# A change to a kernel

A Trainium2 kernel in raw Bass. Each change is traced through the code before it is run; then its result is given, and at the end why.

## The inputs

From the reference program:

~~~python
kernel_name = 'mk_adaln_d2_jaxref_r8_d1f6f8'
~~~

The reference program's inputs, by name, type and shape:

~~~text
L0_attn_x: float32 [16, 512, 128]
L0_attn_in_proj_w: float32 [128, 512]
L0_attn_conv_w: float32 [4, 1, 256]
L0_attn_conv_b: float32 [256]
L0_attn_x_proj_w: float32 [256, 48]
L0_attn_dt_proj_w: float32 [16, 256]
L0_attn_dt_proj_b: float32 [256]
L0_attn_A_log: float32 [256, 16]
L0_attn_D: float32 [256]
L0_attn_out_proj_w: float32 [256, 128]
L0_ffn_gate_w: float32 [8, 128]
L0_ffn_w1: float32 [8, 128, 512]
L0_ffn_b1: float32 [8, 512]
L0_ffn_w2: float32 [8, 512, 128]
L0_ffn_b2: float32 [8, 128]
L0_c: float32 [16, 128]
L0_wmod: float32 [128, 768]
L1_attn_Wq: float32 [128, 16, 64]
L1_attn_Wk: float32 [128, 16, 64]
L1_attn_Wv: float32 [128, 16, 64]
L1_attn_Wo: float32 [16, 64, 128]
L1_attn_proj: float32 [64, 64]
L1_attn_W1: float32 [128, 512]
L1_attn_b1: float32 [512]
L1_attn_W2: float32 [512, 128]
L1_attn_b2: float32 [128]
L1_attn_ln1_g: float32 [128]
L1_attn_ln1_b: float32 [128]
L1_attn_ln2_g: float32 [128]
L1_attn_ln2_b: float32 [128]
L1_ffn_gate_w: float32 [16, 128]
L1_ffn_w1: float32 [16, 64, 128]
L1_ffn_w2: float32 [16, 128, 64]
L1_ffn_sfc1: float32 [256, 128]
L1_ffn_sfc2: float32 [256, 128]
L1_ffn_sfc3: float32 [128, 256]
L1_c: float32 [16, 128]
L1_wmod: float32 [128, 768]
~~~

## The kernel

This version passes the check below. Parts that the changes do not touch are left out, as marked.

~~~python
from contextlib import ExitStack
import concourse.bass as bass
from concourse import mybir
F32 = mybir.dt.float32
F32R = mybir.dt.float32r
BF16 = mybir.dt.bfloat16
U32 = mybir.dt.uint32
ALU = mybir.AluOpType
ACT = mybir.ActivationFunctionType
AX = mybir.AxisListType
RMAX = bass.bass_isa.ReduceOp.max
P = 128
NB, T, D = 16, 512, 128
J = T // P
# ... lines 15 to 41 left out
KEEP, KEEP_N = columns([("ident", P), ("iota", E1), ("wv", HD)])
ONCE, ONCE_N = columns([("wmod0", 6 * D), ("wmod1", 6 * D), ("c0", NB), ("c1", NB),
# ... lines 44 to 54 left out
        self.sem, self.per = sem, per
    def __call__(self, batch, n):
        return self.sem, batch * self.per + n
class Chain:
    def __init__(self, eng, signal):
        self.eng, self.step_of, self.n, self.batch = eng, signal, 0, None
# ... lines 61 to 63 left out
    def step(self, ins):
        self.n += 1
        ins.then_inc(self.step_of.sem, 1)
        self.eng.wait_ge(*self.step_of(self.batch, self.n))
# ... lines 68 to 77 left out
def hold(eng, passed):
    eng.sem_inc(passed, 1)
def norm_dve(dve, ln, src, it, passed):
    norm_stats(dve, ln, src, it, passed)
    norm_apply(dve, ln, src, it)
def norm_stats(dve, ln, src, it, passed):
# ... lines 84 to 88 left out
    hold(dve, passed)
# ... lines 90 to 92 left out
def norm_apply(dve, ln, src, it):
    dve.wait_ge(*ln.rstd(it, 1))
    for j in range(J):
        last = dve.tensor_scalar(ln.xh[:, j, :], src[:, j, :], ln.mv[:, j, 0:1], ln.rs[:, j:j + 1],
                                 ALU.subtract, ALU.mult)
    last.then_inc(ln.xhat.sem, 1)
def norm_pool(pool, ln, half, it, passed):
    pool.wait_ge(*ln.stats(it, 1))
    hold(pool, passed)
# ... lines 102 to 104 left out
def norm_pe(pe, ln, ps, ident, it):
    pe.wait_ge(*ln.xhat(it, 1))
    for j in range(J):
        last = pe.transpose(ps[:, j * P:(j + 1) * P], ln.xh[:, j, :], ident)
# ... lines 109 to 113 left out
def mid(ap, n):
    return ap.unsqueeze(1).to_broadcast([ap.shape[0], n, ap.shape[1]])
def inner(ap, m):
    return ap.unsqueeze(2).to_broadcast([ap.shape[0], ap.shape[1], m])
def adaln_depth2(nc, x, keep, once, one, up1, two, pick16, pickd, out):
    ctx = ExitStack()
    with ctx:
        held = []
        def sem(name):
            held.append(nc.alloc_semaphore(name=name))
# ... lines 124 to 136 left out
        gate_rows = nc.dram_tensor("gate_rows", (4, NB, D), F32, kind="Internal").ap()
        pq_dram = nc.dram_tensor("pq_dram", (P, HD), F32, kind="Internal").ap()
        x2_dram = nc.dram_tensor("x2_dram", (NB, P, J * D), F32, kind="Internal").ap()
        h3_dram = nc.dram_tensor("h3_dram", (NB, P, T), F32, kind="Internal").ap()
        kv_dram = nc.dram_tensor("kv_dram", (NB, P, PR * VW + 1), F32, kind="Internal").ap()
        kept = sbuf(ctx)
        keep_sb = kept("keep_sb", [P, KEEP_N])
        ident, iota, wv = (keep_sb[:, KEEP[n][0]:KEEP[n][0] + KEEP[n][1]] for n in ("ident", "iota", "wv"))
        modc = kept("modc", [P, 2, NB, 4])
# ... lines 146 to 154 left out
        with ExitStack() as part:
# ... lines 156 to 161 left out
            sc = sb("sc", [P, 2 * NB])
            gr_s = sb("gr_s", [NB, T])
            gr_m = sb("gr_m", [NB, T])
            gr = sb("gr", [NB, T])
# ... lines 166 to 168 left out
            with nc.Block() as block:
# ... lines 170 to 185 left out
                def _(act):
                    act.wait_ge(w_in, 32)
                    act.activation(sc[:, :], W("c0", 0, 2 * NB), ACT.Silu).then_inc(c_ready, 1)
# ... lines 189 to 193 left out
                def _(pe):
# ... lines 195 to 202 left out
                    for l in range(2):
                        for k, col in enumerate((0, 1, 3, 4)):
                            at = (l * 4 + k) * NB
                            last = pe.matmul(banks[6][:, at:at + NB], W(f"wmod{l}", col * D, (col + 1) * D),
                                             sc[:, l * NB:(l + 1) * NB], start=True, stop=True)
                    last.then_inc(mods, 1)
                    for l in range(2):
                        for k, col in enumerate((2, 5)):
                            at = (l * 2 + k) * D
                            last = pe.matmul(banks[7][0:NB, at:at + D], sc[:, l * NB:(l + 1) * NB],
# ... lines 213 to 215 left out
                def _(dve):
                    dve.wait_ge(mods, 1)
                    ps = banks[6][:, 0:2 * 4 * NB].rearrange("p (l k b) -> p l b k", l=2, k=4)
# ... lines 219 to 223 left out
                    gp = banks[7][0:NB, :]
                    dve.tensor_scalar(gr_s[:, :], gp, 0.0, 2.0, ALU.is_ge, ALU.mult).then_inc(chain_s, 1)
                    dve.tensor_scalar(gr_m[:, :], gp, -1.0, None, ALU.mult).then_inc(chain_s, 1)
# ... lines 227 to 231 left out
                    dve.scalar_tensor_tensor(gr[:, :], gr_s[:, :], -1.0, gr_m[:, :], ALU.add, ALU.mult)\
                       .then_inc(gr_ready, 1)
            end_part()
        with ExitStack() as part:
# ... lines 236 to 298 left out
            bmx = sb("bmx", [P, 1])
            cb = sb("cb", [P, 1])
            ncb = sb("ncb", [P, 1])
            Ek = sb("Ek", [P, J, HD])
            V = sb("V", [P, J, PR, VW])
            w_in, a_exp, a_neg, init, passed, w_high, w_low = (
# ... lines 305 to 309 left out
            (in_done, xraw, zsilu, conv, xc_ok, xdbl, dtr_ok, s_hi, s_mid, s_rem, s_remb, s_lo, dtps, dtabs, dtexp,
             dtln, dtmax, dt_ok, dtx_ok, acc0, bb, cbc, dec_ok, u_ok, scan, z_ok, accum, yz_ok, oproj, ao_ok,
             x1_ok, chainA) = (sig(n, p) for n, p in (
                 ("in_done", 4), ("xraw", 2), ("zsilu", 2), ("conv", 2), ("xc_ok", 1), ("xdbl", 1), ("dtr_ok", 1),
                 ("s_hi", 1), ("s_mid", 1), ("s_rem", 1), ("s_remb", 1), ("s_lo", 1), ("dtps", 2), ("dtabs", 2),
                 ("dtexp", 1), ("dtln", 1), ("dtmax", 2), ("dt_ok", 1), ("dtx_ok", 1), ("acc0", 1), ("bb", NS),
# ... lines 316 to 327 stand in the diff
            UPS = {2: (0, 1), 3: (2, 3), 4: (4, 5), 5: (6, 7), 6: (8, 9), 7: (10, 11), 8: (12, 13), 9: (14, 15)}
            DOWNS = {3: 0, 4: 1, 5: 2, 6: 3, 7: 4, 8: 5, 9: 6, 10: 7}
# ... lines 330 to 336 stand in the diff
            GATE = {4: 0, 5: 1}
            NORM1, TURN, SILU = 5, 6, 11
            XIN = {7: 0, 8: 1}
            CONV = {8: 0, 9: 1}
            uses = {n: [] for n in range(2, 7)}
# ... lines 342 to 344 left out
            for n, entry in enumerate(ring):
                uses[2 + n % 3].append(entry)
            for e in range(E0):
                uses[5 + e % 2].append((f"down{e}", prod_ok, e + 1))
            keys = [(f"{name}{m}", done, m + 1) for m in range(2 * J)
                    for name, done in (("k", sq_ok), ("d", ush), ("v", vc))]
            for n, entry in enumerate(keys):
# ... lines 352 to 357 stand in the diff
            def free1(pe, name, b):
                entries = uses[bank_of[name]]
                n = [entry[0] for entry in entries].index(name)
                if n > 0:
                    _, done, count = entries[n - 1]
                    pe.wait_ge(*done(b, count))
                elif not isinstance(b, int) or b > 0:
# ... lines 365 to 384 stand in the diff
                        if a is not None:
                            sp.wait_ge(*ao_ok(a, 0))
                            sp.dma_start(ga[:, :], gate_rows[0, a].partition_broadcast(P)).then_inc(ga_in.sem, 16)
                        if b is not None:
                            sp.wait_ge(*x2_ok(b, 0))
                            sp.dma_start(gb[:, :], gate_rows[1, b].partition_broadcast(P)).then_inc(gb_in.sem, 16)
                            sp.wait_ge(*x2_ok(b, 1))
                            sp.dma_start(x2_dram[b], x2[:, :, :].rearrange("p j d -> p (j d)"))\
                              .then_inc(x2_out.sem, 16)
                        if a is not None:
                            sp.dma_start(x1[:, :, :], x_v[a]).then_inc(r_in.sem, 16)
                        if b is not None:
                            sp.wait_ge(*L3.out(b, 1))
                            sp.dma_start(h3_dram[b], hT3[:, :]).then_inc(h3_out.sem, 16)
                    sweep(sp, step)
                    sp.wait_ge(*x2_out(NB, 0))
                    sp.wait_ge(*h3_out(NB, 0))
                    sp.wait_ge(*kv_out(NB, 0))
                staged = Ek[:, :, :].rearrange("p j n -> p (j n)")
                @block.scalar
                def _(act):
# ... lines 406 to 461 left out
                    def modulate2(b):
                        act.wait_ge(*L2.turned(b, 1))
                        act.wait_ge(*up(b, 0))
                        act.activation(hT2[:, :], bank1("turn2"), ACT.Identity, scale=modc[:, 0, b, 3:4],
# ... lines 466 to 468 left out
                    def gate_exp(b):
                        act.wait_ge(*lshift(b, 1))
                        act.activation(ex[:, :, :], lm[:, :, :], ACT.Exp).then_inc(lexp.sem, 1)
                    def keep_gates(b):
                        act.wait_ge(*gturn(b, 1))
                        act.wait_ge(*b2ps(b, 0))
                        act.activation(gT[:, :], bank1("gates")[:, 0:P], ACT.Copy).then_inc(gT_ok.sem, 1)
                    def relu(n, b):
# ... lines 477 to 479 left out
                        act.activation(hid[:, e % 2, f, :], bank1(f"up{n}"), ACT.Relu,
                                       bias=b1c[:, n:n + 1]).then_inc(hid_ok.sem, 1)
                    def modulate3(b):
                        act.wait_ge(*L3.turned(b, 1))
                        act.wait_ge(*vps(b, 0))
                        act.wait_ge(*h3_out(b, 0))
                        act.activation(hT3[:, :], bank1("turn3"), ACT.Identity, scale=modc[:, 1, b, 1:2],
                                       bias=modc[:, 1, b, 0:1]).then_inc(L3.out.sem, 1)
                    def key_tile(m, b):
                        j, s = divmod(m, 2)
                        act.wait_ge(*kps(b, m + 1))
                        act.wait_ge(*ssum(b, m - 1 if m >= 2 else 0))
                        if m < 2:
                            act.wait_ge(*kv_out(b, 0))
                        act.activation(sq[:, m % 2, :], bank1(f"k{m}"), ACT.Square).then_inc(sq_ok.sem, 1)
                        act.wait_ge(*vps(b, m + 1))
                        act.wait_ge(*kv(b, 0))
                        act.activation(V[:, j, 4 * s:4 * s + 4, 0:P],
                                       bank1(f"v{m}").rearrange("p (r d) -> p r d", r=4),
                                       ACT.Copy).then_inc(vc.sem, 1)
                    def key_exp(j, b):
                        act.wait_ge(*ncb_ok(b, 1))
                        act.wait_ge(*ush(b, 2 * J))
                        act.activation(Ek[:, j, :], Ek[:, j, :], ACT.Exp, bias=ncb[:, 0:1]).then_inc(kf.sem, 1)
                    def keep_sums(b):
                        act.wait_ge(*kv(b, 1))
                        act.wait_ge(*ssum(b, 2 * J))
                        act.wait_ge(*kv_out(b, 0))
                        for n, (first, count) in enumerate(((0, 3), (3, 3), (6, 2))):
                            act.activation(kvs[:, first * VW:(first + count) * VW],
                                           banks[5 + n][:, 0:count * VW], ACT.Copy).then_inc(kvs_ok.sem, 1)
# ... lines 511 to 524 stand in the diff
                                    key_tile(m, b)
                            if a is not None and slot + 1 <= NS - 1:
                                decay(slot + 1, a)
                            if b is not None and slot == NORM2:
                                modulate2(b)
                            if b is not None and slot == NORM3:
                                modulate3(b)
                            if n is not None and slot == NS:
                                split_x(n)
                            if b is not None:
                                for m in KEYS.get(slot, ())[1:]:
                                    key_tile(m, b)
                            if a is not None and slot in GATE:
                                silu_z(GATE[slot], a)
                            if n is not None:
                                if slot == TURN:
                                    modulate1(n)
                                if slot in XIN:
                                    keep_x(XIN[slot], n)
                                if slot == SILU:
                                    silu_x(n)
                        if n is not None:
                            round_rest(n)
                            magnitude(0, n)
                            magnitude(1, n)
                            softplus(n)
                        if b is not None:
                            for j in range(J):
                                key_exp(j, b)
# ... lines 554 to 560 stand in the diff
                def _(pool):
                    pool.memset(xpad[:, :, 0:PAD], 0.0).then_inc(init, 1)
                    pool.memset(V[:, :, :, P:VW], 1.0).then_inc(init, 1)
# ... lines 564 to 578 left out
                    def second_residual(b):
                        pool.wait_ge(*fadd(b, E0))
                        pool.wait_ge(*gb_in(b, 16))
                        pool.tensor_tensor(facc[:, :, :], facc[:, :, :], mid(gb[:, :], J), ALU.mult)\
                            .then_inc(x2m.sem, 1)
                        pool.wait_ge(*x2m(b, 1))
                        pool.wait_ge(*x2_out(b, 0))
# ... lines 586 to 606 stand in the diff
                                    add_expert(PRODS[slot], b)
                                if slot == max(PRODS):
                                    second_residual(b)
                                if slot == NORM3:
                                    norm_pool(pool, L3, half, b, passed)
                            if n is not None and slot == NORM1:
                                norm_pool(pool, L1, half, n, passed)
                            if a is not None and slot > 0:
                                add_state(slot - 1, a)
                        if a is not None:
                            norm_pool(pool, L2, half, a, passed)
                        if b is not None:
                            largest_key(b)
                    sweep(pool, step)
                @block.tensor
                def _(pe):
                    pe.wait_ge(w_in, 48)
                    pe.wait_ge(w_low, E0)
                    def turn1(a, n):
                        if a is not None:
                            pe.wait_ge(*zsilu(a, G))
                        norm_pe(pe, L1, banks[7], ident, n)
# ... lines 629 to 649 left out
                    def spread(k, which, a):
# ... lines 651 to 657 left out
                        pe.matmul(banks[which][:, :], pick_sb[:, at:at + 1].to_broadcast([96, P]), S[0:96, :],
                                  start=True, stop=True).then_inc((cbc if which else bb).sem, 1)
                    def out_proj(a):
                        free1(pe, "oproj", a)
                        pe.wait_ge(*yz_ok(a, 1))
                        for j in range(J):
                            for g in range(G):
                                last = pe.matmul(bank1("oproj")[:, j * D:(j + 1) * D], yz[:, g, j * P:(j + 1) * P],
                                                 outw[:, g, :], start=(g == 0), stop=(g == G - 1))
                        last.then_inc(oproj.sem, 1)
                    def turn2(a):
                        free1(pe, "turn2", a)
                        norm_pe(pe, L2, banks[bank_of["turn2"]], ident, a)
                    def gate_logits(a, b):
                        pe.wait_ge(*kvs_ok(b, 0))
# ... lines 673 to 679 left out
                    def turn_gates(b):
                        pe.wait_ge(*gw(b, 1))
                        free1(pe, "gates", b)
                        pe.transpose(bank1("gates")[:, 0:P], gp[:, :, :].rearrange("p j e -> p (j e)"),
                                     ident).then_inc(gturn.sem, 1)
# ... lines 685 to 688 left out
                    def ups(q, b):
                        for n in range(2 * q, 2 * q + 2):
                            e, f = divmod(n, FC)
                            free1(pe, f"up{n}", b)
                            first = e * FF + f * P
                            split_product(pe, bank1(f"up{n}"), (w1_high[:, first:first + P],
                                                                w1_low[:, first:first + P]),
                                          (hT2h[:, :], hT2l[:, :])).then_inc(up.sem, 1)
                    def downs(e, b):
                        pe.wait_ge(*hid_ok(b, FC * (e + 1)))
                        free1(pe, f"down{e}", b)
                        for j in range(J):
                            for f in range(FC):
                                last = pe.matmul(bank1(f"down{e}")[:, j * D:(j + 1) * D],
# ... lines 703 to 705 left out
                    def turn3(b):
                        free1(pe, "turn3", b)
                        norm_pe(pe, L3, banks[bank_of["turn3"]], ident, b)
                    def key_tile(m, b):
                        j, s = divmod(m, 2)
                        if m == 0:
                            pe.wait_ge(*L3.out(b, 1))
                        for name, w, done in (("k", wk, kps), ("d", pk[:, :], dps), ("v", wv, vps)):
# ... lines 714 to 719 stand in the diff
                            free1(pe, "kv1", b)
                            pe.wait_ge(*facc0(b, 1))
                            if a is not None:
                                pe.wait_ge(*zsilu(a, G))
                            if n is not None:
                                pe.wait_ge(*xraw(n, G))
                            pe.wait_ge(*vc(b, 2 * J))
                        pe.wait_ge(*kf(b, j + 1))
                        for pr in range(PR):
                            at = (pr % 3) * VW
                            last = pe.matmul(banks[5 + pr // 3][:, at:at + VW],
                                             Ek[:, j, pr * P:(pr + 1) * P], V[:, j, pr, :],
                                             start=(j == 0 and pr % 3 == 0), stop=(j == J - 1),
# ... lines 733 to 739 stand in the diff
                                spread(k, 1, a)
                            tiles = KEYS.get(slot, ()) if b is not None else ()
# ... lines 742 to 759 stand in the diff
                                key_tile(m, b)
                            if b is not None:
                                if slot in DOWNS:
# ... lines 763 to 781 left out
                                    else:
                                        pe.wait_ge(*xraw(n, XIN[slot]))
                                    in_proj(XIN[slot], n)
# ... lines 785 to 801 stand in the diff
                    dve.wait_ge(a_exp, 1)
                    dve.tensor_scalar(aneg[:, :, :], aneg[:, :, :], -1.0, None, ALU.mult).then_inc(a_neg, 1)
                    dve.wait_ge(init, 3)
# ... lines 805 to 809 left out
                    cA, cB = Chain(dve, chainA), Chain(dve, chainB)
                    def convolve(g, n):
# ... lines 812 to 815 left out
                        cA.step(dve.tensor_scalar(cv[:, g, :], xpad[:, g, PAD:], convw[:, g, PAD:],
                                                  convb[:, g:g + 1], ALU.mult, ALU.add))
                        for k in range(PAD):
                            ins = dve.scalar_tensor_tensor(cv[:, g, :], xpad[:, g, k:k + T],
                                                           convw[:, g, k:k + 1], cv[:, g, :],
                                                           ALU.mult, ALU.add)
# ... lines 822 to 842 left out
                    def softplus(a):
# ... lines 844 to 847 left out
                        dve.tensor_tensor(dtx[:, :, :], dt[:, :, :], xc[:, :, :], ALU.mult).then_inc(dtx_ok.sem, 1)
                        dve.wait_ge(*dtx_ok(a, 1))
                        dve.wait_ge(*oproj(a, 0))
                    def state_input(k, a):
                        dve.wait_ge(*bb(a, k + 1))
                        dve.wait_ge(*scan(a, G * k))
                        dve.tensor_tensor(u[:, :, :], dtx[:, :, :], mid(banks[0][:, :], G), ALU.mult)\
                           .then_inc(u_ok.sem, 1)
                    def scans(k, a):
                        dve.wait_ge(*u_ok(a, k + 1))
                        dve.wait_ge(*z_ok(a, k))
                        for g in range(G):
                            dve.wait_ge(*dec_ok(a, G * k + g + 1))
                            dve.tensor_tensor_scan(h[:, g, :], dec[:, k % 2, g, :], u[:, g, :], 0.0,
                                                   ALU.mult, ALU.add).then_inc(scan.sem, 1)
                    def weigh(k, a):
# ... lines 864 to 866 left out
                        dve.tensor_tensor(zz[:, k % 2, :, :], h[:, :, :], mid(banks[1][:, :], G), ALU.mult)\
                           .then_inc(z_ok.sem, 1)
                    def gated(a):
                        dve.wait_ge(*accum(a, NS))
                        dve.wait_ge(*zsilu(a, G))
                        dve.tensor_tensor(yz[:, :, :], acc[:, :, :], zs[:, :, :], ALU.mult).then_inc(yz_ok.sem, 1)
                    def first_residual(a, b, n):
# ... lines 874 to 880 left out
                        dve.tensor_tensor(ao[:, :, :], bank1("oproj").rearrange("p (j d) -> p j d", j=J),
                                          mid(ga[:, :], J), ALU.mult).then_inc(ao_ok.sem, 1)
# ... lines 883 to 885 left out
                    def gates(b):
                        dve.wait_ge(*logits(b, 1))
                        lg = banks[7][:, 0:J * E0].rearrange("p (j e) -> p j e", j=J)
                        hold(dve, passed)
# ... lines 890 to 892 left out
                        hold(dve, passed)
# ... lines 894 to 897 left out
                        cB.step(dve.tensor_tensor(oh[:, :, :], mid(iota[:, 0:E0], J),
                                                  idx[:, :, 0:1].to_broadcast([P, J, E0]), ALU.is_equal))
                        dve.wait_ge(*lexp(b, 0))
                        dve.tensor_tensor(lm[:, :, :], lg, m8[:, :, 0:1].to_broadcast([P, J, E0]),
                                          ALU.subtract).then_inc(lshift.sem, 1)
                        dve.wait_ge(*lexp(b, 1))
                        cB.step(dve.tensor_reduce(esum[:, :], ex[:, :, :], AX.X, ALU.add))
# ... lines 905 to 907 left out
                        dve.tensor_tensor(gp[:, :, 0:E0], oh[:, :, :], inner(erec[:, :], E0),
                                          ALU.mult).then_inc(gw.sem, 1)
# ... lines 910 to 915 left out
                    def weighted(e, b):
                        dve.wait_ge(*down(b, e + 1))
                        dve.wait_ge(*fadd(b, e - 1 if e >= 2 else 0))
                        dve.tensor_tensor(prod[:, e % 2, :, :],
                                          bank1(f"down{e}").rearrange("p (j d) -> p j d", j=J),
                                          gp[:, :, e:e + 1].to_broadcast([P, J, D]), ALU.mult)\
                           .then_inc(prod_ok.sem, 1)
                    def key_tile(m, b):
                        j, s = divmod(m, 2)
                        dash = bank1(f"d{m}").rearrange("p (h k) -> p h k", h=8)
                        dve.wait_ge(*sq_ok(b, m + 1))
                        dve.tensor_reduce(ssq[:, m, :], sq[:, m % 2, :].rearrange("p (h k) -> p h k", h=8),
                                          AX.X, ALU.add).then_inc(ssum.sem, 1)
                        dve.wait_ge(*dps(b, m + 1))
                        cB.step(dve.tensor_reduce(mxs[:, m:m + 1], dash, AX.XY, ALU.max))
                        dve.wait_ge(*ssum(b, m + 1))
                        dve.wait_ge(*kv(b, 0))
# ... lines 933 to 939 stand in the diff
                            k = slot - 1
                            if b is not None and slot == 0 and a is None:
# ... lines 942 to 944 left out
                            if b is not None and slot == min(UPS):
# ... lines 946 to 949 left out
                            if b is not None:
                                if slot in PRODS:
                                    weighted(PRODS[slot], b)
                                if slot == NORM3:
                                    dve.wait_ge(*x2_ok(b, 1))
                                    norm_stats(dve, L3, x2, b, passed)
                                    if n is not None:
                                        dve.wait_ge(*L1.turned(n, 1))
                                for m in KEYS.get(slot, ())[:0 if slot == KEYS_FROM else 1]:
                                    key_tile(m, b)
                            if n is not None and slot == NORM1:
                                dve.wait_ge(*x_in(n, 16))
                                norm_stats(dve, L1, xs, n, passed)
# ... lines 963 to 966 left out
                            if b is not None and a is not None and slot == NORM2:
# ... lines 968 to 974 left out
                            if b is not None:
                                if slot == LOGITS:
# ... lines 977 to 979 left out
                                for m in KEYS.get(slot, ())[0 if slot == KEYS_FROM else 1:]:
                                    key_tile(m, b)
                            if n is not None:
                                if slot == NORM1:
                                    norm_apply(dve, L1, xs, n)
# ... lines 985 to 994 stand in the diff
                            positive(0, n)
                            positive(1, n)
                        if a is not None:
                            first_residual(a, b, n)
                            dve.wait_ge(*x1_ok(a, 1))
                            norm_stats(dve, L2, x1, a, passed)
# ... lines 1001 to 1004 left out
        sweep_two(nc, ctx, sem, sig, sbuf, banks, pair, ident, iota, wv, pq_dram, modc, ones, half, mxrun, nmx, two, pickd,
                  gate_rows, x2_dram, h3_dram, kv_dram, out_v)
def sweep_two(nc, ctx, sem, sig, sbuf, banks, pair, ident, iota, wv, pq_dram, modc, ones, half, mxrun, nmx, two, pickd,
              gate_rows, x2_dram, h3_dram, kv_dram, out_v):
    with ExitStack() as part:
# ... lines 1010 to 1081 left out
        w_in, init, nmx_ok, passed, w_high, w_low = (
# ... lines 1083 to 1115 left out
        def make_ring(uses, first, size):
            place = {name: n for n, (name, _, _) in enumerate(uses)}
            def bank(name):
                return banks[first + place[name] % size]
            def free(pe, name, b):
                n = place[name]
                if n >= size:
                    _, done, count = uses[n - size]
                    pe.wait_ge(*done(b, count))
                else:
                    back = max(k for k in range(len(uses)) if k % size == n % size)
                    _, done, _ = uses[back]
# ... lines 1128 to 1139 left out
        def sweep(eng, step):
# ... lines 1141 to 1143 left out
            with eng.Fori(2, NB - 1) as i:
                step(i, i - 1, i + 1)
            step(NB - 1, NB - 2, None)
            step(None, NB - 1, None)
        with nc.Block() as block:
            @block.sync
            def _(sp):
# ... lines 1151 to 1173 left out
                with sp.Fori(2, NB - 1) as i:
# ... lines 1175 to 1177 left out
                for d in (NB - 2, NB - 1):
                    load_feed(d)
                    store(d)
                sp.wait_ge(*res_out(NB, 0))
            @block.scalar
            def _(act):
# ... lines 1184 to 1253 left out
                def step(c, d, n):
                    for slot in range(SLOTS):
                        chunks = XQ.get(slot, ()) if d is not None else ()
                        if c is not None and slot < M:
                            square(slot, c)
                        if d is not None and slot == 0:
                            first_norm(d)
                        for q in chunks[:1]:
                            tanh(q, d)
                        if c is not None and slot < M:
                            feature(slot, c)
                        if d is not None and slot == GATES:
                            gates(d)
                        if d is not None and slot == DISPATCH:
                            keep_dispatch(d)
                        if c is not None and at_slot(slot, 1) is not None:
                            keep_features(at_slot(slot, 1), c)
                        if d is not None:
                            for f in WF.get(slot, ()):
                                elu(f, d)
                            if slot == NORM7:
                                modulate(d)
                        for q in chunks[1:]:
                            tanh(q, d)
                        if c is not None and at_slot(slot, 3) is not None:
                            keep_quotient(at_slot(slot, 3), c)
                        if n is not None and slot == HALVES:
                            key_halves(n)
                    if n is not None:
                        keys(n)
                sweep(act, step)
            @block.gpsimd
            def _(pool):
                pool.memset(kvb[:, :, :], 0.0).then_inc(init, 1)
                pool.memset(disp[:, :, :, :], 0.0).then_inc(init, 1)
                pool.tensor_scalar(nmx[:, :], mxrun[:, :], -1.0, None, ALU.mult).then_inc(nmx_ok, 1)
                pool.wait_ge(w_in, 48)
                def step(c, d, n):
                    if d is not None:
                        pool.wait_ge(*gab_in(d, 32))
                        pool.wait_ge(*x3_ok(d, 0))
                        pool.tensor_tensor(gg[:, :], g2, gab[:, 0, :], ALU.mult)
                        pool.tensor_tensor(gbe[:, :], be2, gab[:, 0, :], ALU.mult).then_inc(gg_ok.sem, 1)
                        pool.wait_ge(*gg_ok(d, 1))
                        pool.wait_ge(*x2_in(d, 16))
                        pool.tensor_tensor(x2[:, :, :], x2[:, :, :], mid(gbe[:, :], J), ALU.add).then_inc(t6b.sem, 1)
                        norm_pool(pool, L6, half, d, passed)
                        pool.wait_ge(*L6.xhat(d, 1))
                        pool.tensor_tensor(t6[:, :, :], L6.xh[:, :, :], mid(gg[:, :], J), ALU.mult).then_inc(t6a.sem, 1)
                        pool.wait_ge(*t6a(d, 1))
                        pool.wait_ge(*t6b(d, 1))
                        pool.wait_ge(*ob_ok(d, 0))
                        pool.wait_ge(*L7.xhat(d, 0))
                        pool.tensor_tensor(x3[:, :, :], x2[:, :, :], t6[:, :, :], ALU.add).then_inc(x3_ok.sem, 1)
                        norm_pool(pool, L7, half, d, passed)
                    if c is not None:
                        norm_pool(pool, L5, half, c, passed)
                    if d is not None:
                        pool.wait_ge(*fin(d, 1))
                        pool.wait_ge(*res_out(d, 0))
                        pool.tensor_tensor(ob[:, :, :], x3[:, :, :], fo[:, :, :], ALU.add).then_inc(ob_ok.sem, 1)
                sweep(pool, step)
            @block.tensor
            def _(pe):
# ... lines 1318 to 1337 left out
                def residual(c):
                    pe.wait_ge(*L5.xhat(c, 0))
                    for j in range(J):
                        pe.matmul(banks[4][:, j * D:(j + 1) * D], h3[:, j * P:(j + 1) * P], ident,
                                  start=(j == 0), stop=False, skip_group_check=True)
                def turn_features(m, c):
                    freeC(pe, f"t{m}", c)
                    pe.wait_ge(*qe(c, m + 1))
                    for k in range(4):
                        last = pe.transpose(bankC(f"t{m}")[:, k * P:(k + 1) * P],
                                            uq[:, m % 2, k * P:(k + 1) * P], ident)
# ... lines 1349 to 1359 left out
                def turn_quotient(m, c):
                    freeC(pe, f"a{m}", c)
                    pe.wait_ge(*at_ok(c, m + 1))
                    for k in range(4):
                        last = pe.transpose(bankC(f"a{m}")[:, k * P:(k + 1) * P],
                                            at[:, m % 2, k * P:(k + 1) * P], ident)
# ... lines 1366 to 1380 left out
                def feed_second(f, d):
                    if f == 0:
# ... lines 1383 to 1385 left out
                        for j in range(J):
                            pe.matmul(banks[7][:, j * D:(j + 1) * D], o1T[:, j * P:(j + 1) * P], ident,
# ... lines 1388 to 1401 left out
                def turn_dispatch(d):
                    freeD(pe, "dT", d)
                    pe.wait_ge(*disp_ok(d, 1))
                    for j in range(J):
                        last = pe.transpose(bankD("dT")[0:96, j * P:(j + 1) * P],
                                            disp[:, j, :, :].rearrange("p k e -> p (k e)"), ident)
# ... lines 1408 to 1433 left out
                def step(c, d, n):
                    for slot in range(SLOTS):
                        chunks = XQ.get(slot, ()) if d is not None else ()
                        if c is not None and slot < M:
                            query(slot, c, "q")
                        if d is not None and slot == 0:
                            freeD(pe, "turn5", d)
                            norm_pe(pe, L5, bankD("turn5"), ident, d)
# ... lines 1442 to 1451 left out
                        if d is not None:
                            for f in WF.get(slot, ()):
                                feed_first(f, d)
                            for q in DOWN.get(slot, ()):
# ... lines 1456 to 1458 left out
                        if d is not None and slot == NORM7:
                            freeD(pe, "turn7", d)
                            norm_pe(pe, L7, bankD("turn7"), ident, d)
# ... lines 1462 to 1469 left out
                        if d is not None:
                            for f in WD.get(slot, ()):
# ... lines 1472 to 1486 left out
            def _(dve):
# ... lines 1488 to 1504 left out
                def sum_keys(c):
                    dve.wait_ge(*h3_in(c, 16))
                    dve.wait_ge(*hsb(c, 0))
                    dve.tensor_reduce(hsum[:, :], h3[:, :], AX.X, ALU.add).then_inc(hsum_ok.sem, 1)
                    dve.wait_ge(*hsum_ok(c, 1))
                    dve.wait_ge(*vsps(c, 0))
                    dve.tensor_scalar(hsB[:, :], ones[:, :], hsum[:, 0:1], None, ALU.mult).then_inc(hsb.sem, 1)
                def exponent(m, c):
# ... lines 1513 to 1515 left out
                    dve.tensor_reduce(qs[:, :], qsqb[:, m % 2, :].rearrange("p (h k) -> p h k", h=8),
                                      AX.X, ALU.add).then_inc(qss.sem, 1)
                    dve.wait_ge(*qd(c, m + 1))
                    cC.step(dve.tensor_reduce(qm[:, :], dash, AX.X, ALU.max))
                    cC.step(dve.scalar_tensor_tensor(nb[:, :], qs[:, :], -DIAG, qm[:, :], ALU.mult, ALU.subtract))
# ... lines 1521 to 1523 left out
                def keys(c):
# ... lines 1525 to 1529 left out
                    for k in range(2):
                        r = slice(k * DH, (k + 1) * DH)
                        dve.scalar_tensor_tensor(kvb[r, :, k * HW:k * HW + DH], kvw[r, :, r], sfac[r, 0:1], ev[r, :, r],
                                                 ALU.mult, ALU.add)
                        last = dve.tensor_scalar(kvb[r, :, k * HW + DH:(k + 1) * HW], kvw[r, :, P:VW], sfac[r, 0:1],
                                                 T * EPS_FEAT, ALU.mult, ALU.add)
                    last.then_inc(kvb_ok.sem, 1)
                def quotient(m, c):
# ... lines 1538 to 1544 left out
                    dve.tensor_tensor(at[:, m % 2, :].rearrange("p (b h k) -> p b h k", b=2, h=4),
                                      heads[:, :, :, 0:DH], rds.unsqueeze(3).to_broadcast([P, 2, 4, DH]),
                                      ALU.mult).then_inc(at_ok.sem, 1)
# ... lines 1548 to 1556 left out
                def gates(d):
                    lg = bankD("lg")[:, 0:J * E1].rearrange("p (j e) -> p j e", j=J)
                    dve.wait_ge(*lg_ok(d, 1))
                    hold(dve, passed)
# ... lines 1561 to 1563 left out
                    hold(dve, passed)
# ... lines 1565 to 1570 left out
                    for k, oh in enumerate((oh1, oh2)):
                        cD.step(dve.tensor_tensor(oh[:, :, :], mid(iota[:, 0:E1], J),
                                                  idx[:, :, k:k + 1].to_broadcast([P, J, E1]), ALU.is_equal))
# ... lines 1574 to 1576 left out
                    cD.step(dve.tensor_tensor(gw2[:, :], gex[:, :], gw1[:, :], ALU.mult))
                    cD.step(dve.tensor_tensor(oh1[:, :, :], oh1[:, :, :], inner(gw1[:, :], E1), ALU.mult))
                    cD.step(dve.tensor_tensor(oh2[:, :, :], oh2[:, :, :], inner(gw2[:, :], E1), ALU.mult))
                    dve.wait_ge(*dtp(d, 0))
                    dve.tensor_tensor(disp[:, :, :, 0:E1], oh1[:, :, :].unsqueeze(2).to_broadcast([P, J, 3, E1]),
                                      oh2[:, :, :].unsqueeze(2).to_broadcast([P, J, 3, E1]), ALU.add)\
# ... lines 1583 to 1591 left out
                def silu(q, d):
                    dve.wait_ge(*th_ok(d, q + 1))
                    dve.wait_ge(*hm_ok(d, q - 1 if q >= 2 else 0))
                    dve.scalar_tensor_tensor(sl[:, q % 2, :], th[:, q % 2, :], 1.0, bankD(f"x{q}")[:, :],
                                             ALU.add, ALU.mult).then_inc(sl_ok.sem, 1)
# ... lines 1597 to 1600 left out
                    dve.scalar_tensor_tensor(hm[:, q, :], sl[:, q % 2, :], 0.5, bankD(f"y{q}")[:, :],
                                             ALU.mult, ALU.mult).then_inc(hm_ok.sem, 1)
                def step(c, d, n):
# ... lines 1604 to 1649 left out
                    if d is not None:
                        dve.wait_ge(*mo(d, 1))
                        dve.wait_ge(*ob_ok(d, 0))
                        dve.tensor_tensor(fo[:, :, :], ffn, mid(gab[:, 1, :], J), ALU.mult).then_inc(fin.sem, 1)
# ... lines 1654 to 1656 left out
def kernel(**inputs):
# ... lines 1658 to 1677 left out
    ident = np.eye(P, dtype=np.float32)
# ... lines 1679 to 1726 left out
~~~

## The check

Each version is built for the chip and then run in the instruction-level simulator with its race detector on. The run must end, and the outputs must be finite and agree with the reference within bounds. A version can fail by a data race, a semaphore race, a deadlock, NaN or inf, wrong values, a read of memory that it has not written, or a refusal by the build. The simulator fills memory that was never written with NaN and refuses most reads of bytes that still belong to an earlier tile.

## Change 1, to the kernel above

~~~diff
--- before.py
+++ after.py
@@ -316,12 +316,12 @@
                  ("cbc", NS), ("dec_ok", 2 * NS), ("u_ok", NS), ("scan", 2 * NS), ("z_ok", NS), ("accum", NS),
                  ("yz_ok", 1), ("oproj", 1), ("ao_ok", 1), ("x1_ok", 1), ("chainA", G * (TAPS - 1))))
             (logits, lshift, lexp, gw, gturn, gT_ok, b2ps, facc0, up, hid_ok, down, prod_ok, fadd, x2m, x2_ok,
-             kps, dps, vps, sq_ok, ssum, ush, vc, bmx_ok, call, ncb_ok, mxr, kvc, kf, kv, kvs_ok, chainB) = (
+             kps, dps, vps, sq_ok, ssum, ush, vc, bmx_ok, mxb, call, ncb_ok, mxr, kvc, kf, kv, kvs_ok, chainB) = (
                 sig(n, p) for n, p in (
                     ("logits", 1), ("lshift", 1), ("lexp", 1), ("gw", 1), ("gturn", 1), ("gT_ok", 1), ("b2ps", 1),
                     ("facc0", 1), ("up", E0 * FC), ("hid_ok", E0 * FC), ("down", E0), ("prod_ok", E0), ("fadd", E0),
                     ("x2m", 1), ("x2_ok", 1), ("kps", 2 * J), ("dps", 2 * J), ("vps", 2 * J), ("sq_ok", 2 * J),
-                    ("ssum", 2 * J), ("ush", 2 * J), ("vc", 2 * J), ("bmx_ok", 1), ("call", 1), ("ncb_ok", 1),
+                    ("ssum", 2 * J), ("ush", 2 * J), ("vc", 2 * J), ("bmx_ok", 1), ("mxb", 1), ("call", 1), ("ncb_ok", 1),
                     ("mxr", 1), ("kvc", 1), ("kf", J), ("kv", 1), ("kvs_ok", 3), ("chainB", 5 + 2 * J)))
             SLOTS = NS + 2
             END = SLOTS - 1
@@ -330,7 +330,7 @@
             PRODS = {slot + 1: e for slot, e in DOWNS.items()}
             GATES = 3
             before_gates = 2 * sum(len(qs) for slot, qs in UPS.items() if slot <= GATES)
-            NORM2, LOGITS = 1, 2
+            NORM2, LOGITS, LATE_SUMS = 1, 2, 2
             NORM3 = 12
             KEYS_FROM = 13
             KEYS = {13: (0, 1), 14: (2, 3), 15: (4, 5), 16: (6, 7)}
@@ -352,6 +352,7 @@
                 uses[2 + (n + 3) % 5].append(entry)
             for n in range(2):
                 uses[5 + n].append((f"kv{n}", kvs_ok, n + 1))
+            uses[4].append(("largest", call, 1))
             bank_of = {entry[0]: n for n, entries in uses.items() for entry in entries}
             def bank1(name):
                 return banks[bank_of[name]][:, :]
@@ -365,20 +366,21 @@
                     _, done, count = entries[-1]
                     pe.wait_ge(*done(b - 1, count))
             def sweep(eng, step):
-                step(None, None, 0)
-                step(0, None, 1)
-                step(1, 0, 2)
-                with eng.Fori(2, NB - 1) as i:
-                    step(i, i - 1, i + 1)
-                step(NB - 1, NB - 2, None)
-                step(None, NB - 1, None)
+                step(None, None, 0, None)
+                step(0, None, 1, None)
+                step(1, 0, 2, None)
+                step(2, 1, 3, 0)
+                with eng.Fori(3, NB - 1) as i:
+                    step(i, i - 1, i + 1, i - 2)
+                step(NB - 1, NB - 2, None, NB - 3)
+                step(None, NB - 1, None, NB - 2)
             with nc.Block() as block:
                 @block.sync
                 def _(sp):
                     sp.dma_start(one_sb[:, :], one).then_inc(w_in, 16)
                     sp.dma_start(pick_sb[:, :], pick16).then_inc(w_in, 16)
                     sp.dma_start(Ek[:, :, :].rearrange("p j n -> p (j n)"), up1).then_inc(w_in, 16)
-                    def step(a, b, n):
+                    def step(a, b, n, y):
                         if n is not None:
                             sp.wait_ge(*L1.xhat(n, 0))
                             sp.dma_start(xs[:, :, :], x_v[n]).then_inc(x_in.sem, 16)
@@ -511,14 +513,16 @@
                         act.wait_ge(*kvs_ok(b, 3))
                         act.wait_ge(*kvc(b, 1))
                         act.dma_start(kv_dram[b], kvs[:, :]).then_inc(kv_out.sem, 16)
-                    def step(a, b, n):
+                    def step(a, b, n, y):
                         for slot in range(END):
+                            if y is not None and slot == LOGITS:
+                                keep_sums(y)
                             if b is not None:
-                                if slot == LOGITS:
-                                    gate_exp(b)
                                 for q in UPS.get(slot, ()):
                                     relu(2 * q, b)
                                     relu(2 * q + 1, b)
+                                if slot == LOGITS:
+                                    gate_exp(b)
                                 if slot == GATES:
                                     keep_gates(b)
                                 for m in KEYS.get(slot, ())[:1]:
@@ -554,7 +558,7 @@
                         if n is not None:
                             decay(0, n)
                             skip(n)
-                        if b is not None:
+                        if b is not None and a is None:
                             keep_sums(b)
                     sweep(act, step)
                 @block.gpsimd
@@ -586,21 +590,14 @@
                         pool.wait_ge(*L3.xhat(b, 0))
                         pool.tensor_tensor(x2[:, :, :], x1[:, :, :], facc[:, :, :], ALU.add).then_inc(x2_ok.sem, 1)
                     def largest_key(b):
-                        pool.wait_ge(*bmx_ok(b, 1))
-                        pool.wait_ge(*kf(b, 0))
-                        pool.wait_ge(*kvc(b, 0))
-                        hold(pool, passed)
-                        pool.partition_all_reduce(cb[:, :], bmx[:, :], P, RMAX).then_inc(call.sem, 1)
                         pool.wait_ge(*call(b, 1))
-                        hold(pool, passed)
-                        pool.tensor_scalar(ncb[:, :], cb[:, :], -1.0, None, ALU.mult).then_inc(ncb_ok.sem, 1)
                         pool.wait_ge(*mxr(b, 0))
                         hold(pool, passed)
                         pool.tensor_scalar(mxrun[:, :], mxrun[:, :], cb[:, 0:1], None, ALU.max).then_inc(mxr.sem, 1)
                         pool.wait_ge(*kv_out(b, 0))
                         hold(pool, passed)
                         pool.tensor_copy(kvs[:, PR * VW:], cb[:, :]).then_inc(kvc.sem, 1)
-                    def step(a, b, n):
+                    def step(a, b, n, y):
                         for slot in range(END):
                             if b is not None:
                                 if slot in PRODS:
@@ -714,6 +711,11 @@
                             free1(pe, f"{name}{m}", b)
                             pe.matmul(bank1(f"{name}{m}"), hT3[:, j * P:(j + 1) * P],
                                       w[:, s * T:(s + 1) * T], start=True, stop=True).then_inc(done.sem, 1)
+                    def largest_key(b):
+                        pe.wait_ge(*bmx_ok(b, 1))
+                        free1(pe, "largest", b)
+                        pe.matmul(bank1("largest")[:, 0:P], bmx[:, 0:1].to_broadcast([P, P]), ident,
+                                  start=True, stop=True).then_inc(mxb.sem, 1)
                     def key_sums(j, a, b, n):
                         if j == 0:
                             free1(pe, "kv0", b)
@@ -733,7 +735,7 @@
                                              skip_group_check=True)
                         if j == J - 1:
                             last.then_inc(kv.sem, 1)
-                    def step(a, b, n):
+                    def step(a, b, n, y):
                         for slot in range(END):
                             k = slot - 1
                             if a is not None and k > 0:
@@ -742,18 +744,23 @@
                             if b is not None:
                                 if slot == min(UPS):
                                     pe.wait_ge(*h2_low(b, 1))
+                                for q in UPS.get(slot, ()):
+                                    ups(q, b)
                                 if slot == LOGITS:
                                     gate_logits(a, b)
-                                for q in UPS.get(slot, ()):
-                                    ups(q, b)
                                 if slot == GATES:
                                     turn_gates(b)
                             for m in tiles[:1]:
                                 key_tile(m, b)
                             if a is not None and 0 < k + 1 < NS:
                                 spread(k + 1, 0, a)
+                            if y is not None and slot == 0:
+                                for j in range(LATE_SUMS, J - 1):
+                                    key_sums(j, None, y, None)
                             if b is not None and slot == NORM2:
                                 turn2(b)
+                            if y is not None and slot == NORM2:
+                                key_sums(J - 1, None, y, None)
                             if n is not None and slot == NS:
                                 x_proj(a, n)
                             for m in tiles[1:]:
@@ -785,17 +792,16 @@
                         if n is not None:
                             dt_proj(0, a, n)
                             dt_proj(1, a, n)
+                        if b is not None:
+                            largest_key(b)
                         if a is not None:
                             out_proj(a)
-                        if b is not None:
-                            key_sums(0, a, b, n)
-                            key_sums(1, a, b, n)
                         if n is not None:
                             spread(0, 0, n)
                             spread(0, 1, n)
                         if b is not None:
-                            key_sums(2, a, b, n)
-                            key_sums(3, a, b, n)
+                            for j in range(J if a is None else LATE_SUMS):
+                                key_sums(j, a, b, n)
                     sweep(pe, step)
                 @block.vector
                 def _(dve):
@@ -933,7 +939,7 @@
                         dve.scalar_tensor_tensor(
                             Ek[:, j, s * T:(s + 1) * T].rearrange("p (h k) -> p h k", h=8),
                             inner(ssq[:, m, :], DH), -DIAG, dash, ALU.mult, ALU.add).then_inc(ush.sem, 1)
-                    def step(a, b, n):
+                    def step(a, b, n, y):
                         cA.begin(n)
                         cB.begin(b)
                         for slot in range(END):
@@ -985,10 +991,18 @@
                                 if slot in CONV:
                                     convolve(CONV[slot], n)
                         if b is not None:
-                            dve.wait_ge(*call(b, 0))
+                            dve.wait_ge(*mxb(b, 0))
                             dve.tensor_reduce(bmx[:, :], mxs[:, :], AX.X, ALU.max).then_inc(bmx_ok.sem, 1)
                         if n is not None:
                             split_low(n)
+                        if b is not None:
+                            dve.wait_ge(*mxb(b, 1))
+                            dve.wait_ge(*mxr(b, 0))
+                            dve.wait_ge(*kvc(b, 0))
+                            dve.tensor_reduce(cb[:, :], bank1("largest")[:, 0:P], AX.X, ALU.max).then_inc(call.sem, 1)
+                            dve.wait_ge(*call(b, 1))
+                            dve.wait_ge(*kf(b, 0))
+                            dve.tensor_scalar(ncb[:, :], cb[:, :], -1.0, None, ALU.mult).then_inc(ncb_ok.sem, 1)
                         if a is not None:
                             gated(a)
                         if n is not None:
~~~

### Trace

1. The hunks, in order.
- Signals: new `mxb`, one per batch.
- Constants: `LATE_SUMS = 2`.
- Ring: bank 4 gains a last entry `("largest", call, 1)`.
- `sweep`: each `step` takes a fourth batch `y`; `(2, 1, 3, 0)` is peeled and `Fori` starts at 3.
- sync: signature only.
- scalar: `keep_sums(y)` at the start of slot 2; `gate_exp` moves after the slot's `relu` calls; `keep_sums(b)` at the end only when `a is None`.
- gpsimd: `partition_all_reduce` and the write of `ncb` go.
- tensor: new `largest_key` into bank 4; `ups` before `gate_logits`; sums 2 and 3 of `y` in slots 0 and 1; the end is reordered.
- vector: reads bank 4, writes `cb` and `ncb`.

2. Does every batch get four sums and one `keep_sums`? J = 512/128 = 4. In `step(1, 0, 2, None)`, b=0 gets `range(LATE_SUMS)`, j=0,1. `step(2, 1, 3, 0)` gives y=0 j=2 in slot 0 from `range(LATE_SUMS, J - 1)` and j=3 in slot 1. Fori i=3..14 has b=2..13 and y=1..12. The next call has b=14, y=13; the last has b=15, y=14, and since a is None there, b=15 takes all four. `keep_sums` covers y=0..14 in slot 2 and 15 at the end. In the last step both happen, y=14 first. The counts of `kv`, `kvs_ok` and `kv_out` stay per batch and rise in batch order.

3. Does the matmul give the maximum on every partition? `bmx[:, 0:1].to_broadcast([P, P])` as stationary gives lhsT[k,i] = bmx[k]; with `ident` moving, out[i,j] = bmx[j]. Both operands are F32 in SBUF with 128 partitions; the output is 128 fp32 columns, 512 bytes of one bank, `start=True`. `spread` already uses a zero-step broadcast as stationary. The vector engine reduces the row by max into `cb`, so each partition holds the maximum over all. One PSUM input and a [P,1] SBUF output are legal.

4. Bank 4 reuse. Keys have 24 entries placed at `2 + (n + 3) % 5`; bank 4 holds n=4, 9, 14, 19, and n=19 is `d6`, released by `ush(b, 7)`. `free1` for "largest" waits on that, and `bmx_ok(b,1)` comes later on the vector engine than every key tile. The next batch's first entry of bank 4 waits on `entries[-1]`, now `call(b - 1, 1)`, which is raised by the reduce that reads bank 4. The ring's exact list is left out, but any first entry gets that wait, so PE cannot write over the read.

5. Hazards on the small tensors.
- `bmx`: rewritten after `dve.wait_ge(*mxb(b, 0))`, so the previous matmul has read it.
- `cb`: read by gpsimd for `mxrun` (`mxr`) and `kvs` (`kvc`); its write waits `mxr(b, 0)` and `kvc(b, 0)`. The vector engine's own reading of the old `cb` is an earlier instruction whose `ncb_ok` was not waited on by that engine. So what covers it? `key_exp` waits `ncb_ok(b-1,1)`, then raises `kf`; PE's sums of b-1 wait `kf`, raise `kv`, and the vector engine's `key_tile` of b waits `kv(b, 0)`. That closes it.
- `ncb`: reads `cb` after `call(b, 1)`; its write waits `kf(b, 0)`, all exponentials of earlier batches.
- gpsimd reads `cb` after `call(b, 1)`. `mxrun` is still ordered by `mxr(b, 0)`.

6. Are sums kept in PSUM across the step edge intact? Groups open at j=0 with `start` in banks 5, 6, 7 and stay open until j=3. A foreign `start` there would, as the Trainium skill's PSUM page says, clear written-bits of the whole bank. On PE after j=1 come only the next step's slot 0 (j=2) and slot 1: `spread(k+1, 0, a)` in bank 0, `turn2` in a ring bank of 2..4, then j=3. `gate_logits` in bank 7 is in slot 2 and begins `pe.wait_ge(*kvs_ok(b, 0))`, which is `keep_sums` of b-1 = y complete. Gate projections are in slots 4 and 5, first `XIN` in 7, `turn1` in bank 7 around 6, all behind that wait on PE. `down0` in bank 5 and `down1` in bank 6 wait `kvs_ok` through `entries[-1]`. `spread(0, …, n)` now precedes j=0 and uses banks 0 and 1. The accumulation is undisturbed.

7. Do `Ek` and `V` live long enough? The vector `key_tile` of b waits `kv(b, 0)` before the write of `Ek`, and the scalar copy into `V` waits the same. `kv` of y is raised in slot 1, keys start in slot 13. Closed, no deadlock.

8. `kvs`. `keep_sums(y)` waits `kv(y,1)`, `ssum(y, 2J)`, `kv_out(y, 0)`, `kvc(y, 1)`. The scalar `key_tile` for m<2 waits `kv_out(b, 0)`, which suggests `sq` shares bytes with `kvs`; slot 13 lies after slot 2, and `ssum(y, 2J)` guards the other side. The declarations of `kvs` are left out; a further alias live in slots 0 to 2 cannot be excluded from the print.

9. Deadlock at the end of a middle step, i=5 (a=5, b=4, n=6, y=3). Vector: writes `bmx`, `split_low(6)`, waits `mxb(4,1)`. PE: `dt_proj(0..1)` then `largest_key(4)`; `out_proj(5)`, which needs `yz_ok` from the later `gated(5)`, comes after. Vector's `kvc(4, 0)` needs gpsimd's copy for b=3, which waits `kv_out(3, 0)`: `keep_sums(2)`, issued in slot 2 of step i=4. Available. Scalar `key_exp(·,4)` then runs; PE j=0,1 wait `kf(4,1)` and `kf(4,2)`. The bodies of `dt_proj` and `split_low` are partly left out; the printed order gives neither a dependence on `ncb`.

10. Deadlock in slots 0 to 2 of i=6 (b=5, y=4). PE: j=2 waits `kf(4,3)`, `turn2`, j=3 waits `kf(4,4)`; scalar raised these at the end of its previous step. Scalar in slot 1: `modulate2(5)` needs `turn2`, present. Slot 2: `keep_sums(4)` needs `kv(4,1)`, done in PE slot 1, and `kvc(4,1)` from gpsimd's previous end. PE slot 2: `ups` of up0..up3 on a ring of three; a later one needs `hid_ok`, and the `relu` calls follow `keep_sums` without needing logits. Then `gate_logits`, vector `gates`, `lshift`, and `gate_exp` after `relu`. Both engines were swapped alike: the old order of `gate_exp` first would have stuck against the new PE order, and the moved lines avoid it.

11. Remaining places. `key_sums(j, None, y, None)` never has j=0, so the skipped `zsilu`/`xraw` waits are not needed. For j=0 those waits stay and their producers (slots 4, 5, 7, 8) precede. Every engine's `step` takes `y`. The one more semaphore, `mxb`, in the first sweep's part stays within the 256 on the core, of which some are reserved, by the printed names. `mxb` is raised only by PE once per batch, in order, so no wait is met by another engine. Removed `hold(pool, passed)` calls only drop increments; no printed line waits on `passed`.

12. Weighing: no printed line leads to a failure. The riskiest new access is the half-finished sums in banks 5 to 7 across the step edge, closed by `pe.wait_ge(*kvs_ok(b, 0))` in `gate_logits` and the `kv0`/`kv1` entries; second is bank 4, closed by `call`. What remains uncertain is unseen aliasing. The forecast is that the version passes.

Verdict before the run: it passes the check (chance of passing: 85 in 100).

### Result

The version passed the check. It also gave the right result on a Trainium2 chip.

## Why change 1 passed

A near version deadlocked:

~~~text
DeadlockException: Deadlock detected!
simulate(): machine quiescent with 12 timeline(s) still parked — deadlock:
  Core 0: PE waits for ACT, ACT waits for DVE, DVE waits for PE.
  The program has branches, so an instruction said to be still to come may never run.
  Core 0: PE is stuck at I-2557 (Matmult, kernel.py:111): hid_ok (Sem178) is 0 and must be >= 1. ACT I-408 (Activation, kernel.py:482) would add 1, but comes 2 instructions after I-405, where ACT is stuck; 159 more instructions would add to it.
[cut]
~~~

From that version to this one:

~~~diff
--- before.py
+++ after.py
@@ -519,9 +519,9 @@
                                 keep_sums(y)
                             if b is not None:
-                                if slot == LOGITS:
-                                    gate_exp(b)
                                 for q in UPS.get(slot, ()):
                                     relu(2 * q, b)
                                     relu(2 * q + 1, b)
+                                if slot == LOGITS:
+                                    gate_exp(b)
                                 if slot == GATES:
                                     keep_gates(b)
~~~

The place most easily broken is slot 2, where `LOGITS` coincides with the first entry of `UPS`, `2: (0, 1)`. The change makes PE issue `ups` for up0 to up3 before `gate_logits`. These outputs rotate over three banks, so a later `up` matmul must wait in `free1` until `relu` of an earlier one raises `hid_ok`. On ACT that `relu` must therefore not stand behind anything that needs the logits. `gate_exp` does: it waits `lshift`, DVE raises `lshift` after `logits`, and PE raises `logits` in `gate_logits`, behind the blocked matmul. The passing version puts `gate_exp(b)` after the `relu` loop, so ACT frees the bank first.

The near version differs only in these lines, with `gate_exp` ahead of the loop. Its message gives the cycle: PE waits for ACT, ACT for DVE, DVE for PE. PE is stuck at I-2557 on `hid_ok` ≥ 1 while it is 0. The adder, ACT I-408, follows I-405, where ACT is stuck; I-405 is likely `gate_exp`, and the blocked matmul likely belongs to up3, since the ring's list is left out. The rule is from code and message: every engine runs its printed order, so a bank's release must not sit behind a wait that depends on the blocked writer.

The trace in hindsight. The forecast was right. Step 10 decided it: it ran up0 to up3 on the ring of three and said that `gate_exp` first "would have stuck against the new PE order", which is what the near version's run shows. Step 8 rested on a guess that `sq` shares bytes with `kvs`, whose declarations are left out; step 9 rested partly on the bodies of `dt_proj` and `split_low`, which are left out whole and not partly, as it says, and step 10 on the ring's hidden list. The pass settles these for the checker: no race, stale read or deadlock was found. The chip run gave the right result as well.

To carry over. When matmuls that rotate over a few PSUM banks are moved ahead of other work on PE, check on the engine that frees those banks that the freeing instruction does not stand behind a wait for the work just delayed.
